# A change to a kernel

A Trainium2 kernel in raw Bass. Each change is traced through the code before it is run; then its result is given, and at the end why.

## The inputs

From the reference program:

~~~python
kernel_name = 'mk_macaron_d2_jaxref_r8_7416b0'
~~~

The reference program's inputs, by name, type and shape:

~~~text
L0_attn_x: float32 [4, 1024, 128]
L0_attn_Wq: float32 [128, 128]
L0_attn_bq: float32 [128]
L0_attn_Wk: float32 [128, 128]
L0_attn_bk: float32 [128]
L0_attn_Wv: float32 [128, 128]
L0_attn_bv: float32 [128]
L0_attn_Wo: float32 [128, 128]
L0_attn_bo: float32 [128]
L0_attn_projection: float32 [16, 32, 8]
L0_ffn_expert_sel: float32 [32, 128]
L0_ffn_keys: float32 [32, 128, 64]
L0_ffn_values: float32 [32, 64, 128]
L1_attn_P_q: float32 [16, 128, 64]
L1_attn_P_k: float32 [16, 128, 64]
L1_attn_P_v: float32 [16, 128, 64]
L1_attn_P_o: float32 [16, 128, 64]
L1_ffn_Wg: float32 [128, 8]
L1_ffn_W1: float32 [8, 128, 512]
L1_ffn_b1: float32 [8, 512]
L1_ffn_W2: float32 [8, 512, 128]
L1_ffn_b2: float32 [8, 128]
~~~

## The kernel

This version passes the check below. Parts that the changes do not touch are left out, as marked.

~~~python
from contextlib import ExitStack
from dataclasses import dataclass
from typing import Callable
import concourse.bass as bass
from concourse import mybir
F32 = mybir.dt.float32
F32R = mybir.dt.float32r
BF16 = mybir.dt.bfloat16
I32 = mybir.dt.int32
U32 = mybir.dt.uint32
ALU = mybir.AluOpType
ACT = mybir.ActivationFunctionType
AX = mybir.AxisListType
P = 128
BATCH, SEQ = 4, 1024
T = BATCH * SEQ
NT = T // P
BT = 4
BLK = BT * P
NB = T // BLK
LN_EPS = 1e-5
E0, F0, TOP0 = 32, 64, 4
NF0 = E0 * F0 // P
H0, HD0, FEAT0 = 16, 8, 32
# ... lines 25 to 41 left out
ROWS = E1 * REGION + BLK
# ... lines 43 to 46 left out
class Stage:
    S: dict
    tensor: Callable
    scalar: Callable
    vector: Callable
# ... lines 52 to 57 stand in the diff
    vector: Callable
def build(nc, I, out):
    top = ExitStack()
# ... lines 61 to 73 stand in the diff
    w32_mem = ExitStack()
# ... lines 75 to 78 left out
    hg = sb("hg", [P, 2, BLK], F32)
# ... lines 80 to 84 left out
    HID = 5
    hidden = raw_flat[:, 0:HID * BLK].rearrange("p (s n) -> p s n", n=BLK)
# ... lines 87 to 90 left out
    later = sb("later", [P, T], F32, later_mem)
# ... lines 92 to 94 left out
    ident = sb("ident", [P, P], F32)
    before = sb("before", [P, P], BF16)
# ... lines 97 to 100 left out
    sel32 = sb("sel32", [P, E0], F32)
# ... lines 102 to 105 left out
    kept_nb, kept_rs = sb("kept_nb", [P, NT], F32), sb("kept_rs", [P, NT], F32)
# ... lines 107 to 119 left out
    xn = ed[:, 0]
    oT = ed[:, 1].rearrange("p t d -> p (t d)")
    psum = top.enter_context(nc.psum_tensor("psum", [P, 8, BLK], F32))
    def bank(k):
        return psum[:, k, :]
    def tiles(k):
        return psum[:, k, :].rearrange("p (t d) -> p t d", t=BT)
    def blk(i, n=BLK):
        return bass.ds(i * n, n)
    def spread_gates(pe, dst, i):
        for t in range(BT):
            one = gate[:, bass.ds(i * BT + t, 1), :].rearrange("p a e -> p (a e)")
            for c in range(P // E0):
                last = pe.matmul(dst[c * E0:(c + 1) * E0, t * P:(t + 1) * P], one, ident[:], start=True, stop=True)
        return last
# ... lines 135 to 140 left out
    def ln_step(e, i, k, step, xn_ready, nt=BT):
        xn = ed[:].rearrange("p k t d -> p (k t) d")
# ... lines 143 to 188 left out
        for _ in range(3):
# ... lines 190 to 208 left out
    def split_pe(pe, S, beside=None):
# ... lines 210 to 223 left out
    wo0 = sb("wo0", [P, P], F32, scope)
# ... lines 225 to 251 left out
    k_sum, k_root, rn = (sb(n, [P, BT * H0], F32, scope) for n in ("k_sum", "k_root", "rn"))
    q_norm, q_den, q_num = sb("q_norm", [P, 2, BLK], F32, scope), sb("q_den", [P, BLK], F32, scope), sb("q_num", [P, BLK], F32, scope)
# ... lines 254 to 259 left out
    f_dnh, f_dnl, f_dn = wreg[:, 2, :], wreg[:, 3, :], w32[:, 2, :]
    NV = H1 * DK
    q_h, q_l, k_h, k_l = (wreg[:, 2 + k // 2, (k % 2) * NV:(k % 2 + 1) * NV] for k in range(4))
    v_h, v_l = (wreg[:, 0, k * NV:(k + 1) * NV] for k in range(2))
    o_dn = w32[:, 1, 0:NV]
    def dealt(w):
        return w.rearrange("p (j k e) -> p j k e", j=NF0, e=E0)
    def setup():
        XL = 4
        x_load, w_load, p_load = [sem(f"x_load{k}") for k in range(XL)], sem("w_load"), sem("p_load")
# ... lines 270 to 275 left out
        S = {n: sem("op_" + n) for n in names}
# ... lines 277 to 279 left out
        B_X, B_L, B_P, B_M, B_W, B_V = (0, 1), (2, 3), 4, 5, 6, 7
        HALF = NB // 2
        gtok, left = choice_rooms()
        xT = later[:]
        weights = ((dealt(f_uph), dealt(f_upl), rawU[:].rearrange("p e (j k) -> p j k e", j=NF0)),
                   (f_dnh.rearrange("p (j d) -> p j d", j=NF0), f_dnl.rearrange("p (j d) -> p j d", j=NF0), rawD[:]),
                   (w0[:, 0], w0[:, 1], rawA[:]))
# ... lines 287 to 429 left out
            def normalise(i):
                act.wait_ge(S["set"], i // HALF + 1)
                wait_past(act, S["xT_done"], i - 1)
                for t in range(BT):
                    at = i * BT + t
                    last = act.activation(ed[:, i % 2, t, :], x[:, at, :], ACT.Identity, bias=kept_nb[:, at:at + 1],
                                          scale=kept_rs[:, at:at + 1])
                last.then_inc(S["xn_ready"], 1)
# ... lines 438 to 441 left out
            def squash(i):
                act.wait_ge(S["logit_done"], i + 1)
                wait_past(act, S["gate_set"], i - ROOMS + 1)
                act.activation(gtok[i % ROOMS][:, :, 0:E0], bank(B_L[i % 2])[:, 0:P].rearrange("p (t e) -> p t e", t=BT), ACT.Sigmoid
                               ).then_inc(S["gate_in"], 1)
# ... lines 447 to 492 left out
        def choose(dve, k, parts=(0, 1, 2)):
            if 0 in parts:
                dve.wait_ge(S["gate_in"], k + 1)
            choose_gates(dve, k, S, gtok[k % ROOMS], left, parts)
        def late_dve(dve, i, j):
            if CHOSEN + i < NB and j in (6, 8, 10):
                choose(dve, CHOSEN + i, (j // 2 - 3,))
# ... lines 500 to 533 left out
    GW = E0 + 8 - TOP0
    ROOMS, CHOSEN = 3, 5
    FILL = -1.0
    def product3(pe, dst, wh, wl, i, start=True, stop=True):
# ... lines 538 to 540 left out
    def wait_past(e, semaphore, count):
        if not isinstance(count, int) or count > 0:
            e.wait_ge(semaphore, count)
    def choice_rooms():
        some = row[:].rearrange("p s c w -> p (s c w)")
        rooms = [some[:, a * BT * GW:(a + 1) * BT * GW].rearrange("p (t e) -> p t e", t=BT) for a in range(ROOMS + 1)]
        return rooms[:ROOMS], rooms[ROOMS]
    def choose_gates(dve, k, S, gtok, left, parts=(0, 1, 2)):
# ... lines 549 to 563 left out
            dve.tensor_tensor(gate[:, blk(k, BT), :], gtok[:, :, 0:E0], left[:, :, 0:E0], ALU.subtract).then_inc(S["gate_set"], 1)
# ... lines 565 to 573 left out
    RAW_AT = 2 * P
# ... lines 575 to 605 left out
        raw = found[:, RAW_AT:RAW_AT + BT * E1].rearrange("p (t e) -> p t e", t=BT)
# ... lines 607 to 657 left out
        at = i * BT + t
        last = act.activation(row_of(i)[:, t, :, 0:P], x[:, at:at + 1, :].to_broadcast([P, 2, P]), ACT.Identity,
                              bias=kept_nb[:, at:at + 1], scale=kept_rs[:, at:at + 1])
# ... lines 661 to 777 left out
        act.activation(raw_q, raw_q, ACT.Copy, scale=-LOGIT_SCALE).then_inc(H["q_scaled"], 1)
# ... lines 779 to 797 left out
    MOE_AT = 7
# ... lines 799 to 817 left out
    def gated(ph, ahead, choose_late, nf, up, dn, scale):
        names = ["up_done", "g_done", "g_copied", "hg_done", "hi_done", "lo_dve", "lo_pool", "dn_done", "oT_ready",
                 "back_done", "added", "xn_ready", "xT_done", "xh_done", "xl_done", "step", "blanked"]
        S = {n: sem(f"{ph}_{n}") for n in names}
        B_UP, B_G, B_OUT, B_BACK, B_XT = (0, 1, 3), 2, (4, 7), 5, 6
# ... lines 823 to 850 left out
        def next_xT(pe, i):
            pe.wait_ge(S["xn_ready"], i + 1)
            wait_past(pe, S["xl_done"], i)
            for t in range(BT):
                last = pe.transpose(tiles(B_XT)[:, t, :], xn[:, t, :], ident[:])
            last.then_inc(S["xT_done"], 1)
        def next_high(act, i):
            act.wait_ge(S["xT_done"], i + 1)
            act.activation(xh[:, blk(i)], bank(B_XT), ACT.Copy).then_inc(S["xh_done"], 1)
        def add_residual(dve, i):
            dve.wait_ge(S["back_done"], i + 1)
            xb = x[:, blk(i, BT), :]
            dve.tensor_tensor(xb, xb, tiles(B_BACK), ALU.add).then_inc(S["added"], 1)
        def normalise(dve, i, k):
            if k == 0:
                dve.wait_ge(S["added"], i + 1)
            if k == LN_STEPS - 1 and i > 0:
                dve.wait_ge(S["xT_done"], i)
            ln_step(dve, i, k, S["step"], S["xn_ready"])
        def next_low(dve, i):
            dve.wait_ge(S["xh_done"], i + 1)
            dve.tensor_tensor(xl[:, blk(i)], bank(B_XT), xh[:, blk(i)].bitcast(F32),
                              ALU.subtract).then_inc(S["xl_done"], 1)
        def late_pe(pe):
            next_xT(pe, NB - 1)
        def late_act(act):
            next_high(act, NB - 1)
        def late_dve(dve, n):
            if n == 0:
                add_residual(dve, NB - 1)
            elif n <= LN_STEPS:
                normalise(dve, NB - 1, n - 1)
            elif n == LN_STEPS + 1:
                next_low(dve, NB - 1)
        def tensor(pe):
# ... lines 886 to 898 left out
            def down_product(i, j, at, odd):
                n = i * nf + j
                s = j % SLOTS
                dst = bank(B_OUT[odd])
# ... lines 903 to 937 left out
        def scalar(act):
            def copy_gates(i):
                act.wait_ge(S["g_done"], i + 1)
                wait_past(act, S["hg_done"], (i - 1) * nf)
                act.activation(r[:, i % 2, :], bank(B_G), ACT.Copy).then_inc(S["g_copied"], 1)
# ... lines 943 to 1002 left out
        def gpsimd(pool):
            def low(i, j, first):
# ... lines 1005 to 1008 left out
                pool.tensor_tensor(hl[:, j % SLOTS, :], kept[n % len(kept)], hh[:, j % SLOTS, :].bitcast(F32),
                                   ALU.subtract).then_inc(S["lo_pool"], 1)
# ... lines 1011 to 1015 left out
        def sync(sp):
# ... lines 1017 to 1023 stand in the diff
        if first:
# ... lines 1025 to 1030 stand in the diff
        gtok, left = (r[:, a, 0:BT * GW].rearrange("p (t e) -> p t e", t=BT) for a in range(2))
        B_UP, B_G, B_OUT, B_TURN, B_R = (0, 1, 2), 3, (4, 7), 5, 6
# ... lines 1033 to 1053 left out
        def col(w, j):
# ... lines 1055 to 1060 stand in the diff
                last.then_inc(S["routed"], 1)
            def gates_of(i):
                wait_past(pe, S["g_copied"], i)
                if first:
                    pe.wait_ge(S["gate_set"], i + 1)
                else:
                    pe.wait_ge(ahead["p_kept"], i // (NB // BATCH) + 1)
                spread_gates(pe, bank(B_G), i).then_inc(S["g_done"], 1)
# ... lines 1069 to 1080 stand in the diff
                pe.wait_ge(S["oT_ready"], k + 1)
                wait_past(pe, S["xT_copied"], k)
                if first:
                    pe.wait_ge(S["gate_in"], min(k + 2, NB))
# ... lines 1085 to 1087 left out
            def turn_x(k):
                pe.wait_ge(S["added"], k + 1)
# ... lines 1090 to 1100 left out
            def count(k):
                pe.wait_ge(S["pick_step"], COUNT_AT * (k + 1))
                chosen = m16[:, :, blk(k, BT)].rearrange("p (c e) t -> p e c t", c=2)
                w = 2 * E1 * BT
# ... lines 1105 to 1119 stand in the diff
                    if first and j == ROUTE and i < NB - 1:
                        route(i + 1)
# ... lines 1122 to 1134 left out
            pe.wait_ge(S["g_copied"], NB)
            count_all(pe, S)
        def scalar(act):
# ... lines 1138 to 1144 stand in the diff
                act.activation(oT, bank(B_OUT[k % 2]), ACT.Copy, scale=scale).then_inc(S["oT_ready"], 1)
            def copy_xT(k):
                act.wait_ge(S["xT_done"], k + 1)
                wait_past(act, S["logit_done"], k)
                act.activation(xT, bank(B_TURN), ACT.Copy).then_inc(S["xT_copied"], 1)
            def squash(i):
                act.wait_ge(S["routed"], i + 1)
# ... lines 1152 to 1164 stand in the diff
                        squash(i + 1)
                    for k in blocks_at(i, j, COPY):
                        copy_xT(k)
                    for k in blocks_at(i, j, ROOT):
                        deviation(act, k, S)
# ... lines 1170 to 1176 left out
            if first:
                act.wait_ge(M["split"], E1)
                act.wait_ge(S["gate_set"], NB)
# ... lines 1180 to 1184 left out
        def vector(dve):
            def apply_gates(i, j):
                n = i * nf + j
                dve.wait_ge(S["up_done"], n + 1)
# ... lines 1189 to 1195 stand in the diff
                    last = dve.tensor_tensor(out, raw, gates_now, ALU.mult)
                last.then_inc(S["hid_done"], 1)
            def add_residual(k):
                dve.wait_ge(S["back_done"], k + 1)
                xb = x[:, blk(k, BT), :]
                dve.tensor_tensor(xb, xb, tiles(B_TURN), ALU.add).then_inc(S["added"], 1)
# ... lines 1202 to 1204 left out
            def choose(i, parts=(0, 1, 2)):
# ... lines 1206 to 1216 stand in the diff
                        apply_gates(i, j)
                    if i == 0 and closing:
                        closing.vector(dve, j)
# ... lines 1220 to 1237 left out
            dve.tensor_tensor(L, L, kept_rs[:].unsqueeze(2).to_broadcast([P, NT, E1]), ALU.mult).then_inc(S["logits_scaled"], 1)
            positions(dve, S)
        def gpsimd(pool):
            def paced(k, m):
                return min(nf * (k + 1) + PLACE + 2 + m * nf // 8, NB * nf)
            if first:
                moe_low(pool, M, 0)
            else:
                pool.wait_ge(ahead["blanked"], 16 * (ROWS // BLK))
            for k in range(NB):
# ... lines 1248 to 1253 stand in the diff
        def sync(sp):
            if first:
                moe_load(sp, M)
                sp.wait_ge(S["dn_done"], NB * nf)
                heads_load(sp, H, S)
        S["heads"] = H
        return Stage(S, tensor, scalar, vector, gpsimd, sync)
    UNROLL = SEQ // BLK
    KVN = P + 1 + HPC
    NORMS = 8
    def measure_step(dve, k, n, S):
# ... lines 1265 to 1294 left out
    def deviation(act, k, S):
        act.wait_ge(S["step"], NORMS * k + 2)
        act.activation(rs[:], mv[:, :, 1], ACT.Sqrt, bias=ln_eps[:]).then_inc(S["root"], 1)
# ... lines 1298 to 1303 left out
    def linear_kv(ahead, late):
        names = ("kv_done", "f_done", "biased", "squared", "reduced", "rooted", "n_set", "inv", "spread", "scaled", "f_ready", "cleared",
                 "sums_done", "fin_step", "y_ready", "turned", "kept", "summed", "ks_read", "w_load")
        S = {n: sem(f"a0_{n}") for n in names}
        B_F, B_KV, B_X, B_T = (0, 1, 2), (3, 4), (5, 6), 7
# ... lines 1309 to 1315 left out
        STEPS = NB + UNROLL + 2
# ... lines 1317 to 1385 left out
        def sync(sp):
            sp.wait_ge(ahead["dn_done"], NB * NF0)
            values = I["L0_ffn_values"].rearrange("e (j k) d -> k e j d", j=NF0)
            for k in range(P // E0):
                sp.dma_start(f_dn.rearrange("p (j d) -> p j d", j=NF0)[k * E0:(k + 1) * E0], values[k]
                             ).then_inc(S["w_load"], 16)
            sp.wait_ge(S["w_load"], 16 * (P // E0))
# ... lines 1393 to 1425 left out
            dve.tensor_scalar(kv_flat[:, b, :], bank(B_T)[:, 2 * P:2 * P + 2], YAT_EPS, None, ALU.mult).then_inc(S["ks_read"], 1)
        def end_pe(pe, i):
# ... lines 1428 to 1432 left out
        def end_dve(dve, i):
# ... lines 1434 to 1438 left out
        def vector(dve):
            def bias(i, a):
# ... lines 1441 to 1486 left out
            for i in range(NB + 2):
# ... lines 1488 to 1520 left out
                for b in batch_at(i, KEEP):
                    if b < BATCH - 1:
                        keep(dve, b)
                for b in batch_at(i, SPREAD):
                    if b < BATCH - 2:
                        spread_dve(dve, b)
# ... lines 1527 to 1541 stand in the diff
                product3(pe, bank(B_Q), w0[:, 0, 0], w0[:, 1, 0], i).then_inc(S["q_done"], 1)
# ... lines 1543 to 1550 left out
            def attend(i, k):
                if k == 0:
                    pe.wait_ge(S["relu_done"], NCH * (i + 1))
                    wait_past(pe, S["num_set"], i)
# ... lines 1555 to 1560 left out
                last.then_inc(S["den_done" if k else "num_done"], 1)
# ... lines 1562 to 1611 stand in the diff
                wait_past(act, S["nn_done"], i)
                act.activation(q_sq, bank(B_Q), ACT.Square, bias=bcol[:, 0:1]).then_inc(S["squared"], 1)
            def root(i):
                act.wait_ge(S["nn_done"], i + 1)
                wait_past(act, S["n_set"], i)
                act.activation(q_raw, bank(B_Q), ACT.Sqrt).then_inc(S["rooted"], 1)
            def features(i, c):
                n = i * NCH + c
                act.wait_ge(S["s_done"], n + 1)
# ... lines 1621 to 1664 stand in the diff
                dve.wait_ge(S["num_done"], i + 1)
                wait_past(dve, S["o_ready"], i)
                dve.scalar_tensor_tensor(q_num[:], q_norm[:, i % 2, :], kv_flat[:, i // UNROLL, 0:1], bank(B_NUM), ALU.mult, ALU.add
                                         ).then_inc(S["num_set"], 1)
            def denominator(i):
                dve.wait_ge(S["den_done"], i + 1)
                wait_past(dve, S["d_turned"], i)
                dve.scalar_tensor_tensor(q_den[:], q_norm[:, i % 2, :], kv_flat[:, i // UNROLL, 1:2], bank(B_DEN), ALU.mult, ALU.add
                                         ).then_inc(S["den_step"], 1)
# ... lines 1674 to 1718 stand in the diff
        S = {n: sem(f"{ph}_{n}") for n in names}
        for n in ("x_load", "to_load", "y_sent"):
            S[n] = [sem(f"{ph}_{n}{a}") for a in range(2)]
        return S
    def moe_experts(S, before):
# ... lines 1724 to 1726 left out
        xb = xl[:, 0:4 * BLK].rearrange("p (a k n) -> p a k n", a=2, k=2)
        x_in = row[:].rearrange("p s c w -> p (s c w)")[:, 0:2 * BLK].rearrange("p (a t d) -> p a t d", a=2, t=BT)
        y_row = ed
        gates = gate[:].rearrange("p t e -> p (t e)")
        hid = [r[:, 0, :], r[:, 1, :], gates[:, 0:BLK], gates[:, BLK:]]
        yT = hg[:, 0, :]
        B_UP, B_OUT, B_BACK, B_XT = (0, 1, 2, 3), (4, 7), 5, 6
# ... lines 1734 to 1752 left out
        def sync(sp):
            def rows_from(sp, b):
                first = sp.value_load(row_at[0:1, bass.ds(b.n + 1, 1)], min_val=0, max_val=ROWS - BLK)
                return rows[bass.ds(first, BLK), :].rearrange("(t p) w -> p t w", p=P)
            def one(b):
# ... lines 1758 to 1771 left out
        def tensor(pe):
# ... lines 1773 to 1779 left out
            def up(b, j):
# ... lines 1781 to 1786 left out
                dst, cols = bank(B_UP[j]), slice(j * P, (j + 1) * P)
# ... lines 1788 to 1791 left out
            def down(b, j):
# ... lines 1793 to 1797 left out
                dst, cols = bank(B_OUT[b.odd]), slice(j * P, (j + 1) * P)
# ... lines 1799 to 1809 left out
            def one(b):
# ... lines 1811 to 1844 left out
            def next_high(b):
                act.wait_ge(S["xt_done"], b.n + 1)
                if b.past(2):
                    act.wait_ge(S["up_done"], (b.n - 1) * Q)
                act.activation(xb[:, b.odd, 0], bank(B_XT), ACT.Copy).then_inc(S["xh_done"], 1)
# ... lines 1850 to 1891 left out
            def next_low(b):
                dve.wait_ge(S["xh_done"], b.n + 1)
                dve.tensor_tensor(xb[:, b.odd, 1], bank(B_XT), xb[:, b.odd, 0].bitcast(F32), ALU.subtract
                                  ).then_inc(S["xl_done"], 1)
# ... lines 1896 to 1952 left out
    def moe_combine(before, S, beside=None):
        final = beside is None
        B_XT = (4, 5, 6, 7)
# ... lines 1956 to 1963 left out
        def sync(sp):
            for a in range(2):
                sp.wait_ge(before["y_sent"][a], 16 * BT * ((SPARSE + 1 - a) // 2))
            for i in range(NB):
                wait_past(sp, S["added"], i - AHEAD + 1)
                sp.dma_start(slots[:, 0, i % AHEAD], answers_v[:, 0, blk(i, BT), :]).then_inc(y_in[i % AHEAD], 16)
                sp.dma_start(slots[:, 1, i % AHEAD], answers_v[:, 1, blk(i, BT), :]).then_inc(y_in[i % AHEAD], 16)
# ... lines 1971 to 1984 left out
            def normalise(i):
                for t in range(BT):
                    at = i * BT + t
                    last = act.activation(normal[:, at, :], x[:, at, :], ACT.Identity, bias=v_all[:, at:at + 1],
                                          scale=y_all[:, at:at + 1])
                last.then_inc(S["xn_act"], 1)
# ... lines 1991 to 2049 left out
            def normalise(i):
                for t in range(BT):
                    at = i * BT + t
                    last = dve.tensor_scalar(normal[:, at, :], x[:, at, :], aggr[:, at, 0:1], y_all[:, at:at + 1],
                                             ALU.subtract, ALU.mult)
                last.then_inc(S["xn_dve"], 1)
# ... lines 2056 to 2067 left out
        def gpsimd(pool):
            for i in range(0 if final else NB):
                pool.wait_ge(S["summed"], i + 1)
                xb = x[:, blk(i, BT), :]
                pool.tensor_tensor(xb, xb, slots[:, 0, i % AHEAD], ALU.add).then_inc(S["added"], 1)
# ... lines 2073 to 2082 left out
    def softmax_diagonal(split, used):
        names = ("projected", "out_act", "out_dve", "k_hi", "k_lo", "q_hi", "q_lo", "multiplied", "scored", "mx_done", "diag_in",
                 "exp_done", "own_turned", "arg_set", "all_exp", "inverted", "p_set", "p_kept", "blanked")
        S = {n: sem(f"a1_{n}") for n in names}
# ... lines 2087 to 2169 left out
        def sync(sp):
            blank_rows(sp, S["blanked"])
# ... lines 2172 to 2279 left out
        def end_pe(pe, j):
# ... lines 2281 to 2286 left out
        def end_dve(dve, j):
# ... lines 2288 to 2351 left out
        opening = Beside(open_pe, open_act, open_dve)
        closing = Beside(end_pe, end_act, end_dve)
        return Stage(S, tensor, scalar, vector, gpsimd, sync), opening, closing
    whole = sb("whole", [P, E1], I32)
# ... lines 2356 to 2397 stand in the diff
        split["y_in"] = [sem(f"m0c_y_in{a}") for a in range(4)]
# ... lines 2399 to 2409 stand in the diff
        combine_2 = moe_combine(experts_2.S, last)
# ... lines 2411 to 2416 stand in the diff
                softmax.sync(sp)
                sort_2.sync(sp)
                experts_2.sync(sp)
# ... lines 2420 to 2425 stand in the diff
                softmax.tensor(pe)
                sort_2.tensor(pe)
                experts_2.tensor(pe)
# ... lines 2429 to 2434 stand in the diff
                softmax.scalar(act)
                sort_2.scalar(act)
                experts_2.scalar(act)
# ... lines 2438 to 2443 stand in the diff
                softmax.vector(dve)
                sort_2.vector(dve)
                experts_2.vector(dve)
# ... lines 2447 to 2452 stand in the diff
                softmax.gpsimd(pool)
# ... lines 2454 to 2462 stand in the diff
        'L1_attn_P_k', 'L1_attn_P_v', 'L1_attn_P_o', 'L1_ffn_Wg', 'L1_ffn_W1', 'L1_ffn_b1', 'L1_ffn_W2', 'L1_ffn_b2']
_OUTS = [((BATCH, SEQ, P), 'float32')]
# ... lines 2465 to 2480 left out
~~~

## The check

Each version is built for the chip and then run in the instruction-level simulator with its race detector on. The run must end, and the outputs must be finite and agree with the reference within bounds. A version can fail by a data race, a semaphore race, a deadlock, NaN or inf, wrong values, a read of memory that it has not written, or a refusal by the build. The simulator fills memory that was never written with NaN and refuses most reads of bytes that still belong to an earlier tile. The race detector takes semaphore waits and drains, with what follows from them, as order. Queue order serves between TensorE's matmuls and transposes, except in the row-tile case below; on another engine it does not order a compute instruction's write after an earlier compute instruction's read, whatever the distance. It also counts as data races, when nothing orders them, two engines on one PSUM bank and 32-partition quadrant, reads included; two matmuls from different row tiles of one tiling mode into one bank and quadrant; and two Pool instructions in which different Q7 cores both read or both write the same 16 partitions, the cores being counted from each operand's start partition. A wait on an engine's compute instruction covers its earlier compute instructions. Most reads of SBUF or PSUM bytes last written under another tensor's name are refused, padding included.

## Change 1, to the kernel above

~~~diff
--- before.py
+++ after.py
@@ -52,6 +52,14 @@
     gpsimd: Callable
     sync: Callable
 @dataclass
+class Gates:
+    S: dict
+    route: Callable
+    squash: Callable
+    choose: Callable
+    spread: Callable
+    copy: Callable
+@dataclass
 class Beside:
     tensor: Callable
     scalar: Callable
@@ -61,13 +69,12 @@
     def sb(name, shape, dt, stack=top):
         return stack.enter_context(nc.sbuf_tensor(name, shape, dt))
     held = []
+    free = []
     def sem(name):
+        if free:
+            return free.pop()
         held.append(nc.alloc_semaphore(name))
         return held[-1]
-    def end_phase():
-        nc.clear_and_free_semaphores(list(held))
-        nc.all_engine_barrier()
-        held.clear()
     x = sb("x", [P, NT, P], F32)
     xh = sb("xh", [P, T], F32R)
     xl = sb("xl", [P, T], F32R)
@@ -1017,7 +1024,7 @@
             sp.wait_ge(ahead["consts"], 2)
             blank_rows(sp, S["blanked"])
         return Stage(S, tensor, scalar, vector, gpsimd, sync), Beside(late_pe, late_act, late_dve)
-    def sorted_ffn(ph, nf, up, dn, relu, scale, first=False, ahead=None, closing=None):
+    def sort_sems(ph, first):
         names = ("up_done", "g_done", "g_copied", "hid_done", "dn_done", "oT_ready", "back_done", "added", "step", "root", "scaled",
                  "xT_done", "xT_copied", "logit_done", "r_init", "pick_step", "place_step", "counted", "filled", "tagged", "spaced", "all_counted",
                  "end_step", "logits_scaled", "pos_step", "listed", "sorted", "exp_done")
@@ -1025,6 +1032,29 @@
             names += ("routed", "gate_in", "cleared", "max_done", "top_set", "rest_set", "gate_set")
         S = {n: sem(f"{ph}_{n}") for n in names}
         S["sent"] = [sem(f"{ph}_sent{a}") for a in range(2)]
+        return S
+    def first_gates(S):
+        rooms, left = choice_rooms()
+        gtok = rooms[0]
+        def route(pe, dst):
+            for t in range(BT):
+                last = pe.matmul(dst[:, t * E0:(t + 1) * E0], later[:, blk(t, P)], sel32[:], start=True, stop=True)
+            last.then_inc(S["routed"], 1)
+        def squash(act, src):
+            act.wait_ge(S["routed"], 1)
+            act.activation(gtok[:, :, 0:E0], src[:, 0:P].rearrange("p (t e) -> p t e", t=BT), ACT.Sigmoid).then_inc(S["gate_in"], 1)
+        def choose(dve, parts):
+            if 0 in parts:
+                dve.wait_ge(S["gate_in"], 1)
+            choose_gates(dve, 0, S, gtok, left, parts)
+        def spread(pe, dst):
+            pe.wait_ge(S["gate_set"], 1)
+            spread_gates(pe, dst, 0).then_inc(S["g_done"], 1)
+        def copy(act, src):
+            act.wait_ge(S["g_done"], 1)
+            act.activation(hg[:, 1, :], src, ACT.Copy).then_inc(S["g_copied"], 1)
+        return Gates(S, route, squash, choose, spread, copy)
+    def sorted_ffn(S, nf, up, dn, relu, scale, first=False, ahead=None, closing=None, weights=None, used=()):
         H, M = (heads_sems(), moe_sems()) if first else (None, None)
         ROUTE, SQUASH, CHOICE = 9, 10, (11, 12, 13)
         GATES_AT = nf - 2 if first else nf - 3
@@ -1055,6 +1085,7 @@
             return w[:, j * P:(j + 1) * P]
         def tensor(pe):
             def route(i):
+                pe.wait_ge(ahead["xl_done"], i + 1)
                 wait_past(pe, S["xT_copied"], i - 1)
                 for t in range(BT):
                     last = pe.matmul(bank(B_TURN)[:, t * E0:(t + 1) * E0], later[:, blk(i * BT + t, P)], sel32[:], start=True, stop=True)
@@ -1069,12 +1100,16 @@
             def up_product(i, j):
                 n = i * nf + j
                 wait_past(pe, S["hid_done"], n - len(B_UP) + 1)
+                if first and j == 0:
+                    pe.wait_ge(ahead["xl_done"], i + 1)
                 product3(pe, bank(B_UP[n % len(B_UP)]), col(up[0], j), col(up[1], j), i).then_inc(S["up_done"], 1)
             def down_product(i, j):
                 n = i * nf + j
                 if j == 0:
                     wait_past(pe, S["oT_ready"], i - 1)
                 pe.wait_ge(S["hid_done"], n + 1)
+                if first and n == 0:
+                    pe.wait_ge(weights, 16 * (P // E0))
                 pe.matmul(bank(B_OUT[i % 2]), col(dn, j), hidden[:, n % HID, :], start=(j == 0), stop=(j == nf - 1)
                           ).then_inc(S["dn_done"], 1)
             def back(k):
@@ -1105,15 +1140,13 @@
                 for a, m in enumerate((before, onesb)):
                     last = pe.matmul(bank(B_R)[:, a * w:(a + 1) * w], m[:], chosen, start=True, stop=True)
                 last.then_inc(S["counted"], 1)
-            if first:
-                route(0)
             for i in range(PERIODS):
                 for j in range(nf):
                     if i < NB:
                         up_product(i, j)
                     if i == 0 and closing:
                         closing.tensor(pe, j)
-                    if i == 0 and j == 2:
+                    if not first and i == 0 and j == 2:
                         gates_of(0)
                     for k, m in behind(i, j):
                         down_product(k, m)
@@ -1138,7 +1171,7 @@
             def copy_gates(i):
                 act.wait_ge(S["g_done"], i + 1)
                 wait_past(act, S["hid_done"], (i - 1) * nf)
-                act.activation(hg[:, i % 2, :], bank(B_G), ACT.Copy).then_inc(S["g_copied"], 1)
+                act.activation(hg[:, 1 - i % 2, :], bank(B_G), ACT.Copy).then_inc(S["g_copied"], 1)
             def evacuate(k):
                 act.wait_ge(S["dn_done"], nf * (k + 1))
                 wait_past(act, S["back_done"], k)
@@ -1152,13 +1185,14 @@
                 wait_past(act, S["gate_set"], i)
                 act.activation(gtok[:, :, 0:E0], bank(B_TURN)[:, 0:P].rearrange("p (t e) -> p t e", t=BT), ACT.Sigmoid
                                ).then_inc(S["gate_in"], 1)
-            if first:
-                squash(0)
-            copy_gates(0)
+            if not first:
+                copy_gates(0)
             for i in range(PERIODS):
                 for j in range(nf):
                     if i == 0 and closing:
                         closing.scalar(act, j)
+                    if first and j == MOE_AT and i == 0:
+                        act.wait_ge(ahead["added"], NB)
                     if first and j == MOE_AT and i < E1:
                         moe_high(act, M, i)
                     if first and j == SQUASH and i < NB - 1:
@@ -1189,7 +1223,7 @@
                 if j == 0:
                     dve.wait_ge(S["g_copied"], i + 1)
                 wait_past(dve, S["dn_done"], n - HID + 1)
-                raw, gates_now, out = bank(B_UP[n % len(B_UP)]), hg[:, i % 2, :], hidden[:, n % HID, :]
+                raw, gates_now, out = bank(B_UP[n % len(B_UP)]), hg[:, 1 - i % 2, :], hidden[:, n % HID, :]
                 if relu:
                     last = dve.scalar_tensor_tensor(out, raw, 0.0, gates_now, ALU.max, ALU.mult)
                 else:
@@ -1206,11 +1240,12 @@
                 if 0 in parts:
                     dve.wait_ge(S["gate_in"], i + 1)
                     wait_past(dve, S["step"], NORMS * (i - 1))
+                    if i == 1:
+                        dve.wait_ge(ahead["step"], NORMS * NB)
                 choose_gates(dve, i, S, gtok, left, parts)
             if first:
                 dve.memset(gtok[:, :, E0:], FILL).then_inc(S["cleared"], 1)
                 dve.wait_ge(S["cleared"], 1)
-                choose(0)
             for i in range(PERIODS):
                 for j in range(nf):
                     if i < NB:
@@ -1248,6 +1283,9 @@
                 if first and k + 1 < E1:
                     moe_low(pool, M, k + 1)
                 send_rows(pool, k, S, paced)
+                if k == 0:
+                    for one in used:
+                        pool.sem_clear(one)
             if first:
                 pool.wait_ge(S["spaced"], NB)
                 apart(pool, spare_p).then_inc(S["spaced"], 1)
@@ -1527,15 +1565,34 @@
         return Stage(S, tensor, scalar, vector, gpsimd, sync), end_pe, end_dve
     feat_q = [raw_flat[:, a * NCH * BLK:(a + 1) * NCH * BLK].rearrange("p (c n) -> p c n", c=NCH) for a in range(2)]
     q_sq, r_wide, o_cols, q_raw = r[:, 0, :], r[:, 1, :], hg[:, 0, :], hg[:, 1, :]
-    def linear_q(ahead, end_pe, end_dve):
+    def linear_q(ahead, end_pe, end_dve, gates):
         names = ("q_done", "squared", "nn_done", "rooted", "n_set", "s_done", "relu_done", "num_done", "den_done", "num_set", "den_step",
                  "den_set", "d_turned", "inv", "wide", "w_turned", "o_ready", "y_done", "added", "step", "root", "scaled", "xn_ready",
-                 "xT_done", "xT_out")
+                 "xT_done", "xT_out", "xl_done")
         S = {n: sem(f"a0q_{n}") for n in names}
         B_Q, B_S, B_NUM, B_DEN, B_T, B_XT, B_Y = 0, (1, 2), 3, 4, 5, 6, 7
-        STEPS = NB + 4
+        OWN_STEPS, ROUTE_AT, CHOOSE_AT, SPREAD_AT = NB + 1, NB - 2, NB - 1, NB
         def there(i):
             return 0 <= i < NB
+        def turn_wide(pe, i):
+            pe.wait_ge(S["wide"], i + 1)
+            for t in range(BT):
+                last = pe.transpose(tiles(B_T)[:, t, :], r_wide[:, t * P:(t + 1) * P], ident[:])
+            last.then_inc(S["w_turned"], 1)
+        def project(pe, i):
+            pe.wait_ge(S["o_ready"], i + 1)
+            wait_past(pe, S["added"], i)
+            if i == 0:
+                pe.wait_ge(ahead["ks_read"], BATCH)
+            for t in range(BT):
+                last = pe.matmul(tiles(B_Y)[:, t, :], o_cols[:, t * P:(t + 1) * P], wo0[:], start=True, stop=True)
+            last.then_inc(S["y_done"], 1)
+        def next_xT(pe, i):
+            pe.wait_ge(S["xn_ready"], BT * (i + 1))
+            wait_past(pe, S["xT_out"], i)
+            for t in range(BT):
+                last = pe.transpose(tiles(B_XT)[:, t, :], xn[:, t, :], ident[:])
+            last.then_inc(S["xT_done"], 1)
         def tensor(pe):
             def query(i):
                 wait_past(pe, S["rooted"], i)
@@ -1562,50 +1619,65 @@
             def turn_den(i):
                 pe.wait_ge(S["den_set"], i + 1)
                 wait_past(pe, S["o_ready"], i)
+                if i + 1 == ROUTE_AT:
+                    pe.wait_ge(gates.S["gate_in"], 1)
+                if i + 1 == SPREAD_AT:
+                    pe.wait_ge(gates.S["g_copied"], 1)
                 for t in range(BT):
                     last = pe.transpose(tiles(B_T)[:, t, :], q_den[:, t * P:(t + 1) * P], ident[:])
                 last.then_inc(S["d_turned"], 1)
-            def turn_wide(i):
-                pe.wait_ge(S["wide"], i + 1)
-                for t in range(BT):
-                    last = pe.transpose(tiles(B_T)[:, t, :], r_wide[:, t * P:(t + 1) * P], ident[:])
-                last.then_inc(S["w_turned"], 1)
-            def project(i):
-                pe.wait_ge(S["o_ready"], i + 1)
-                wait_past(pe, S["added"], i)
-                if i == 0:
-                    pe.wait_ge(ahead["ks_read"], BATCH)
-                for t in range(BT):
-                    last = pe.matmul(tiles(B_Y)[:, t, :], o_cols[:, t * P:(t + 1) * P], wo0[:], start=True, stop=True)
-                last.then_inc(S["y_done"], 1)
-            def next_xT(i):
-                pe.wait_ge(S["xn_ready"], BT * (i + 1))
-                wait_past(pe, S["xT_out"], i)
-                for t in range(BT):
-                    last = pe.transpose(tiles(B_XT)[:, t, :], xn[:, t, :], ident[:])
-                last.then_inc(S["xT_done"], 1)
-            for i in range(STEPS):
+            for i in range(OWN_STEPS):
                 if there(i):
                     query(i)
                     features(i, 0)
                 end_pe(pe, i)
                 if there(i - 2):
-                    turn_wide(i - 2)
+                    turn_wide(pe, i - 2)
                 if there(i):
                     features(i, 1)
                     norms(i)
                     features(i, 2)
                 if there(i - 2):
-                    project(i - 2)
+                    project(pe, i - 2)
+                if i == ROUTE_AT:
+                    pe.wait_ge(S["xl_done"], 1)
+                    gates.route(pe, bank(B_T))
+                if i == SPREAD_AT:
+                    gates.spread(pe, bank(B_T))
                 if there(i - 1):
                     attend(i - 1, 0)
                     attend(i - 1, 1)
                 if there(i):
                     features(i, 3)
                 if there(i - 3):
-                    next_xT(i - 3)
+                    next_xT(pe, i - 3)
                 if there(i - 1):
                     turn_den(i - 1)
+        def late_pe(pe, j):
+            if j == 1:
+                turn_wide(pe, NB - 1)
+            if j == 3:
+                project(pe, NB - 1)
+            if j == 5:
+                next_xT(pe, NB - 2)
+            if j == 10:
+                next_xT(pe, NB - 1)
+        def widen(act, i):
+            act.wait_ge(S["inv"], i + 1)
+            wait_past(act, S["w_turned"], i)
+            act.activation(r_wide.rearrange("p (g d) -> p g d", d=HD0), rn[:].unsqueeze(2).to_broadcast([P, BT * H0, HD0]),
+                           ACT.Copy).then_inc(S["wide"], 1)
+        def normalise(act, i):
+            act.wait_ge(S["scaled"], i + 1)
+            wait_past(act, S["xT_done"], i)
+            for t in range(BT):
+                at = i * BT + t
+                act.activation(xn[:, t, :], x[:, at, :], ACT.Identity, bias=kept_nb[:, at:at + 1],
+                               scale=kept_rs[:, at:at + 1]).then_inc(S["xn_ready"], 1)
+        def next_high(act, i):
+            act.wait_ge(S["xT_done"], i + 1)
+            act.activation(xh[:, blk(i)], bank(B_XT), ACT.Copy)
+            act.activation(later[:, blk(i)], bank(B_XT), ACT.Copy).then_inc(S["xT_out"], 1)
         def scalar(act):
             def square(i):
                 act.wait_ge(S["q_done"], i + 1)
@@ -1621,44 +1693,65 @@
                 wait_past(act, S["den_done"], i - 1)
                 act.activation(feat_q[i % 2][:, c, :], bank(B_S[n % len(B_S)]), ACT.Relu, bias=bp_cols[:, c:c + 1]
                                ).then_inc(S["relu_done"], 1)
-            def widen(i):
-                act.wait_ge(S["inv"], i + 1)
-                wait_past(act, S["w_turned"], i)
-                act.activation(r_wide.rearrange("p (g d) -> p g d", d=HD0), rn[:].unsqueeze(2).to_broadcast([P, BT * H0, HD0]),
-                               ACT.Copy).then_inc(S["wide"], 1)
-            def normalise(i):
-                act.wait_ge(S["scaled"], i + 1)
-                wait_past(act, S["xT_done"], i)
-                for t in range(BT):
-                    at = i * BT + t
-                    act.activation(xn[:, t, :], x[:, at, :], ACT.Identity, bias=kept_nb[:, at:at + 1],
-                                   scale=kept_rs[:, at:at + 1]).then_inc(S["xn_ready"], 1)
-            def next_high(i):
-                act.wait_ge(S["xT_done"], i + 1)
-                act.activation(xh[:, blk(i)], bank(B_XT), ACT.Copy)
-                act.activation(later[:, blk(i)], bank(B_XT), ACT.Copy).then_inc(S["xT_out"], 1)
-            for i in range(STEPS):
+            for i in range(OWN_STEPS):
                 if there(i - 2):
-                    widen(i - 2)
+                    widen(act, i - 2)
                 if there(i):
                     square(i)
                     features(i, 0)
                     features(i, 1)
                 if there(i - 4):
-                    next_high(i - 4)
+                    next_high(act, i - 4)
                 if there(i):
                     root(i)
                     features(i, 2)
+                if i == ROUTE_AT:
+                    gates.squash(act, bank(B_T))
+                if i == SPREAD_AT:
+                    act.wait_ge(S["n_set"], NB)
+                    gates.copy(act, bank(B_T))
                 if there(i - 3):
                     deviation(act, i - 3, S)
-                    normalise(i - 3)
+                    normalise(act, i - 3)
                 if there(i):
                     features(i, 3)
+        def late_act(act, j):
+            if j == 0:
+                widen(act, NB - 1)
+            if j == 1:
+                next_high(act, NB - 3)
+            if j == 2:
+                deviation(act, NB - 2, S)
+            if j == 4:
+                normalise(act, NB - 2)
+            if j == 6:
+                next_high(act, NB - 2)
+                deviation(act, NB - 1, S)
+            if j == 9:
+                normalise(act, NB - 1)
+            if j == 11:
+                next_high(act, NB - 1)
         def gpsimd(pool):
             for i in range(NB):
                 pool.wait_ge(S["rooted"], i + 1)
                 wait_past(pool, S["den_set"], i - 1)
                 pool.tensor_scalar(q_norm[:, i % 2, :], q_raw, NORM_EPS, None, ALU.add).then_inc(S["n_set"], 1)
+        def inverse(dve, i):
+            dve.wait_ge(S["d_turned"], i + 1)
+            wait_past(dve, S["wide"], i)
+            dve.reciprocal(rn[:], bank(B_T).rearrange("p (g d) -> p g d", d=HD0)[:, :, 0]).then_inc(S["inv"], 1)
+        def quotient(dve, i):
+            dve.wait_ge(S["num_set"], i + 1)
+            dve.wait_ge(S["w_turned"], i + 1)
+            wait_past(dve, S["y_done"], i)
+            dve.tensor_tensor(o_cols, q_num[:], bank(B_T), ALU.mult).then_inc(S["o_ready"], 1)
+        def add_residual(dve, i):
+            dve.wait_ge(S["y_done"], i + 1)
+            xb = x[:, blk(i, BT), :]
+            dve.tensor_tensor(xb, xb, tiles(B_Y), ALU.add).then_inc(S["added"], 1)
+        def next_low(dve, i):
+            dve.wait_ge(S["xT_out"], i + 1)
+            dve.tensor_tensor(xl[:, blk(i)], later[:, blk(i)], xh[:, blk(i)].bitcast(F32), ALU.subtract).then_inc(S["xl_done"], 1)
         def vector(dve):
             def numerator(i):
                 dve.wait_ge(S["n_set"], i + 1)
@@ -1674,45 +1767,67 @@
                 dve.wait_ge(S["den_step"], 2 * i + 1)
                 dve.scalar_tensor_tensor(q_den[:], q_norm[:, i % 2, :], DEN_MIN, q_den[:], ALU.mult, ALU.max).then_inc(S["den_set"], 1)
                 apart(dve, spare_v).then_inc(S["den_step"], 1)
-            def inverse(i):
-                dve.wait_ge(S["d_turned"], i + 1)
-                wait_past(dve, S["wide"], i)
-                dve.reciprocal(rn[:], bank(B_T).rearrange("p (g d) -> p g d", d=HD0)[:, :, 0]).then_inc(S["inv"], 1)
-            def quotient(i):
-                dve.wait_ge(S["num_set"], i + 1)
-                dve.wait_ge(S["w_turned"], i + 1)
-                wait_past(dve, S["y_done"], i)
-                dve.tensor_tensor(o_cols, q_num[:], bank(B_T), ALU.mult).then_inc(S["o_ready"], 1)
-            def add_residual(i):
-                dve.wait_ge(S["y_done"], i + 1)
-                xb = x[:, blk(i, BT), :]
-                dve.tensor_tensor(xb, xb, tiles(B_Y), ALU.add).then_inc(S["added"], 1)
-            def next_low(i):
-                dve.wait_ge(S["xT_out"], i + 1)
-                dve.tensor_tensor(xl[:, blk(i)], later[:, blk(i)], xh[:, blk(i)].bitcast(F32), ALU.subtract)
-            for i in range(STEPS):
+            for i in range(OWN_STEPS):
                 end_dve(dve, i)
                 if there(i - 2):
-                    inverse(i - 2)
+                    inverse(dve, i - 2)
                 if there(i - 3):
-                    add_residual(i - 3)
+                    add_residual(dve, i - 3)
                     for k in range(2):
                         measure_step(dve, i - 3, k, S)
+                if i == CHOOSE_AT:
+                    dve.wait_ge(S["step"], NORMS * (i - 3) + 2)
+                    gates.choose(dve, (0,))
                 if there(i - 2):
-                    quotient(i - 2)
+                    quotient(dve, i - 2)
                 if there(i - 3):
                     measure_step(dve, i - 3, 2, S)
+                if i == CHOOSE_AT:
+                    gates.choose(dve, (1,))
                 if there(i - 4):
-                    next_low(i - 4)
+                    next_low(dve, i - 4)
+                if i == CHOOSE_AT:
+                    gates.choose(dve, (2,))
                 if there(i - 3):
                     for k in range(3, NORMS):
                         measure_step(dve, i - 3, k, S)
                 if there(i - 1):
                     numerator(i - 1)
                     denominator(i - 1)
+        def late_dve(dve, j):
+            if j == 0:
+                inverse(dve, NB - 1)
+                add_residual(dve, NB - 2)
+                for k in range(2):
+                    measure_step(dve, NB - 2, k, S)
+            if j == 2:
+                quotient(dve, NB - 1)
+                measure_step(dve, NB - 2, 2, S)
+                next_low(dve, NB - 3)
+            if j == 3:
+                for k in range(3, 6):
+                    measure_step(dve, NB - 2, k, S)
+            if j == 4:
+                for k in range(6, NORMS):
+                    measure_step(dve, NB - 2, k, S)
+            if j == 5:
+                add_residual(dve, NB - 1)
+                for k in range(2):
+                    measure_step(dve, NB - 1, k, S)
+            if j == 6:
+                measure_step(dve, NB - 1, 2, S)
+            if j == 7:
+                next_low(dve, NB - 2)
+                for k in range(3, 5):
+                    measure_step(dve, NB - 1, k, S)
+            if j == 8:
+                for k in range(5, NORMS):
+                    measure_step(dve, NB - 1, k, S)
+            if j == 12:
+                next_low(dve, NB - 1)
         def sync(sp):
             pass
-        return Stage(S, tensor, scalar, vector, gpsimd, sync)
+        return Stage(S, tensor, scalar, vector, gpsimd, sync), Beside(late_pe, late_act, late_dve)
     def experts_sems(ph):
         names = ("up_done", "act_done", "hi_done", "lo_done", "dn_done", "xt_done", "xh_done", "xl_done", "w_up", "w_dn",
                  "b1_set", "b2_set", "oT_ready", "back_done", "y_out", "spaced", "weight_step", "weighted")
@@ -2356,42 +2471,17 @@
     iota8 = sb("iota8", [P, E1], F32)
     ffn = dict(nf=NF0, up=(f_uph, f_upl), scale=0.5)
     heads = dict(nf=NF2, up=(v_h, v_l), scale=1.0)
-    def first_half():
+    def program():
         opening, choose_late = setup()
         ffn_1, late = gated("f0", opening.S, choose_late, dn=(f_dnh, f_dnl), **ffn)
         keys, end_pe, end_dve = linear_kv(ffn_1.S, late)
-        queries = linear_q(keys.S, end_pe, end_dve)
-        with nc.Block() as block:
-            @block.sync
-            def _(sp):
-                opening.sync(sp)
-                ffn_1.sync(sp)
-                keys.sync(sp)
-            @block.gpsimd
-            def _(pool):
-                opening.gpsimd(pool)
-                ffn_1.gpsimd(pool)
-                keys.gpsimd(pool)
-                queries.gpsimd(pool)
-            @block.tensor
-            def _(pe):
-                opening.tensor(pe)
-                ffn_1.tensor(pe)
-                keys.tensor(pe)
-                queries.tensor(pe)
-            @block.scalar
-            def _(act):
-                opening.scalar(act)
-                ffn_1.scalar(act)
-                keys.scalar(act)
-                queries.scalar(act)
-            @block.vector
-            def _(dve):
-                opening.vector(dve)
-                ffn_1.vector(dve)
-                keys.vector(dve)
-                queries.vector(dve)
-    def second_half():
+        over = list(held)
+        sort_S = sort_sems("f1", True)
+        began = len(held)
+        queries, q_late = linear_q(keys.S, end_pe, end_dve, first_gates(sort_S))
+        over += held[began:]
+        sort = sorted_ffn(sort_S, dn=f_dn, relu=True, first=True, ahead=queries.S, closing=q_late, weights=keys.S["w_load"], used=over, **ffn)
+        free.extend(over)
         names = ("scaled", "summed", "added", "step", "measured", "gathered", "root", "shifted", "xn_act", "xn_dve", "xT_done", "xh_done",
                  "xl_done")
         split = {n: sem("m0c_" + n) for n in names}
@@ -2399,11 +2489,10 @@
         E = experts_sems("m0e")
         used = [one for n, k in E.items() if n != "y_sent" for one in (k if isinstance(k, list) else [k])] + split["y_in"]
         E2 = dict(E, y_sent=[sem(f"m1e_y_sent{a}") for a in range(2)])
-        sort = sorted_ffn("f1", dn=f_dn, relu=True, first=True, **ffn)
         experts_of = moe_experts(E, sort.S)
-        softmax, opening, closing = softmax_diagonal(split, used)
-        combine = moe_combine(experts_of.S, split, opening)
-        sort_2 = sorted_ffn("a1o", dn=o_dn, relu=False, ahead=softmax.S, closing=closing, **heads)
+        softmax, unit_first, closing = softmax_diagonal(split, used)
+        combine = moe_combine(experts_of.S, split, unit_first)
+        sort_2 = sorted_ffn(sort_sems("a1o", False), dn=o_dn, relu=False, ahead=softmax.S, closing=closing, **heads)
         experts_2 = moe_experts(E2, sort_2.S)
         last = {n: sem("m1c_" + n) for n in ("summed", "added", "stored")}
         last["y_in"] = split["y_in"]
@@ -2411,6 +2500,10 @@
         with nc.Block() as block:
             @block.sync
             def _(sp):
+                opening.sync(sp)
+                ffn_1.sync(sp)
+                keys.sync(sp)
+                queries.sync(sp)
                 sort.sync(sp)
                 experts_of.sync(sp)
                 combine.sync(sp)
@@ -2420,6 +2513,10 @@
                 combine_2.sync(sp)
             @block.tensor
             def _(pe):
+                opening.tensor(pe)
+                ffn_1.tensor(pe)
+                keys.tensor(pe)
+                queries.tensor(pe)
                 sort.tensor(pe)
                 experts_of.tensor(pe)
                 combine.tensor(pe)
@@ -2429,6 +2526,10 @@
                 combine_2.tensor(pe)
             @block.scalar
             def _(act):
+                opening.scalar(act)
+                ffn_1.scalar(act)
+                keys.scalar(act)
+                queries.scalar(act)
                 sort.scalar(act)
                 experts_of.scalar(act)
                 combine.scalar(act)
@@ -2438,6 +2539,10 @@
                 combine_2.scalar(act)
             @block.vector
             def _(dve):
+                opening.vector(dve)
+                ffn_1.vector(dve)
+                keys.vector(dve)
+                queries.vector(dve)
                 sort.vector(dve)
                 experts_of.vector(dve)
                 combine.vector(dve)
@@ -2447,6 +2552,10 @@
                 combine_2.vector(dve)
             @block.gpsimd
             def _(pool):
+                opening.gpsimd(pool)
+                ffn_1.gpsimd(pool)
+                keys.gpsimd(pool)
+                queries.gpsimd(pool)
                 sort.gpsimd(pool)
                 experts_of.gpsimd(pool)
                 combine.gpsimd(pool)
@@ -2454,9 +2563,7 @@
                 sort_2.gpsimd(pool)
                 experts_2.gpsimd(pool)
                 combine_2.gpsimd(pool)
-    first_half()
-    end_phase()
-    second_half()
+    program()
     top.close()
 _INS = ['L0_attn_x', 'L0_attn_Wq', 'L0_attn_bq', 'L0_attn_Wk', 'L0_attn_bk', 'L0_attn_Wv', 'L0_attn_bv', 'L0_attn_Wo',
         'L0_attn_bo', 'L0_attn_projection', 'L0_ffn_expert_sel', 'L0_ffn_keys', 'L0_ffn_values', 'L1_attn_P_q',
~~~

### Trace

1. The diff, in order.
- A `Gates` record is added. `sem` now pops from `free`, and `end_phase` (clear plus all-engine barrier) is removed.
- `sort_sems` is split out. `first_gates` routes, squashes, chooses, spreads and copies block 0, using `choice_rooms()` and `hg[:, 1]`.
- Sort tensor: `route` and `up_product` wait on `ahead["xl_done"]` at `i + 1`. The first down product waits on `weights`. `route(0)` is removed.
- Sort scalar and vector: the `hg` slot becomes `1 - i % 2`, and waits on `ahead["added"]` and `ahead["step"]` are added.
- Sort pool: at `k == 0`, after `send_rows`, every semaphore in `used` is cleared.
- `linear_q`: `STEPS` becomes `OWN_STEPS = 9`, the rest moves to late functions, `xl_done` is added, and block 0's gates use bank 5.
- `program`: one Block holds both halves. `over` is built, passed as `used`, then put in `free`.

2. The removed barrier ordered the first sort against the queries. Does `up_product(0, 0)` overwrite bank 0 while ScalarE's `root(7)` reads it? `turn_den(7)` has `i + 1 == SPREAD_AT` (8) and waits for `g_copied` 1. ScalarE waits `n_set` 8 before `gates.copy`, and Pool's eighth `n_set` follows `rooted` 8. TensorE is therefore behind the last read of bank 0. Banks 1 and 2 held features 28 to 31, whose reads end at `relu_done` 32, awaited in `attend(7, 0)`. Both close.

3. Is bank 5 shared safely? Route is issued at i=6 after `project(4)`. The bank's earlier content was `turn_wide(4)`, read by `quotient(4)`, and `project(4)` waits `o_ready` 5. `turn_den(5)` then waits `gate_in` 1, so squash has read the bank. At i=8, spread follows `project(6)` and `o_ready` 7, and `turn_den(7)` waits `g_copied` 1. The bank closes.

4. `hg`: `gates.copy` writes `hg[:, 1]`, which is `q_raw`, after `n_set` 8, so Pool has read its last value. `apply_gates(0, j)` reads `1 - 0 = 1`, which matches. Block 1 goes to slot 0, which is `o_cols`. Its last use is `project(7)` at j=3, and TensorE issues the gates of block 1 near j = nf - 2 = 14 before ScalarE copies them. A matmul stream completes in program order per the Trainium skill's page "TensorE: Matmul & The Clock Gate". The slots agree.

5. `hidden` shares `raw_flat` with `feat_q`. `apply_gates(0, 0)` waits `up_done` 1, and that product comes after `attend(7, 1)` on TensorE, so those reads are finished. Bank 4 (`B_DEN`) becomes `B_OUT[0]`, and `down_product(0, 0)` waits `hid_done` 1, after VectorE's denominator instruction. Closed.

6. Late queue order. Does some wait in period 0 precede its own producer? At j=0 ScalarE widens 7 after VectorE's `inverse(7)`. TensorE turns at j=1, VectorE forms the quotient at j=2, TensorE projects at j=3, and VectorE adds at j=5. ScalarE's `deviation(7)` is at j=6, and `normalise(7)` at j=9 follows VectorE's steps at j=8. TensorE transposes at j=10, ScalarE copies at j=11, and VectorE forms `xl` 7 at j=12. ScalarE's wait for `added` 8 is at j=7, after the addition at j=5. No cycle shows. The `xl_done` count reaches 8 in period 0.

7. The fill columns of `rooms[0]` and the bodies of `choose_gates` and `send_rows` are left out. Nothing is concluded from them.

8. Which semaphores are in `over`? `over = list(held)` takes opening, `gated` and `linear_kv`. `sort_S` is then allocated and excluded by `began = len(held)`. `linear_q` follows, and `over += held[began:]` takes every `a0q_` semaphore, among them `a0q_xl_done`. `free` is still empty then, so all of these are in `held`. The same object serves as `ahead["xl_done"]` through `ahead=queries.S`.

9. When is it cleared? Pool runs `for k in range(NB)`, calls `send_rows(pool, 0, S, paced)`, then `for one in used: pool.sem_clear(one)`. `paced(0, m)` is 16 + PLACE + 2 + 2m, capped at 128. With m from 0 to 7 it is 18 + PLACE up to 32 + PLACE. Block 0's sending thus ends around period 2 or 3 of 8. Which semaphore it is compared with is left out.

10. Who waits afterwards? `up_product(i, 0)` runs `pe.wait_ge(ahead["xl_done"], i + 1)` for every i in 0..7 when `first`. `route(i + 1)` waits for `i + 2` up to i=6. First trip: 1, met by `next_low(0)` at i=4 of the queries. Middle trip: `up_product(4, 0)` needs 5. Last trip: `up_product(7, 0)` needs 8. The increments are eight in all, the last at j=12 of period 0. After the clear the value is 0 and nothing in the printed code raises it again during this sort. The list goes to `free` for later stages, whose instructions come after the sort in each queue.

11. Could TensorE be past every such wait when Pool clears? `up_product(7, 0)` is product 112, and `hid_done` through `wait_past(pe, S["hid_done"], n - 2)` keeps TensorE within two or three products of VectorE. Pool's pace for k=0 reaches only the forties or so, and later blocks have their own paces up to 128. Nothing holds the clear until the last route. A TensorE wait for 4 or 5 therefore meets 0 and stays.

12. Do the other consumers survive the clear? `weights` is awaited only at n=0, `ahead["added"]` only at i=0, and `ahead["step"]` only for `choose(1)` in period 0. Those are past. Only `xl_done` is awaited in later periods.

13. Weighing. The clear of `a0q_xl_done` is also unordered with TensorE's later waits, so a semaphore-race report is the alternative. The waits before the clear are plausibly covered by the paced count, while the next one after it can never be met. TensorE would stop at about period 3, VectorE would stop for want of `up_done`, and the rest follow. The forecast is a hang, with the semaphore race second.

Verdict before the run: it deadlocks (chance of passing: 6 in 100).

### Result

The version failed with a semaphore race.

~~~text
SemaphoreRace: Pool (I-19013) clears semaphore 238:a0q_xl_done from 8 to 0 and is not ordered after PE (I-3313)'s wait for it >= 4, which this update can make false again: on hardware the wait may pass before that, after it, or never.
~~~

## Trying a fix

Steps 8 to 11 and 13 found it: Pool's `sem_clear` takes `a0q_xl_done` from 8 to 0, unordered after TensorE's wait for 4. All its waits must precede block 0's clear; one wait for `NB` at `up_product(1, 0)` covers every later block without keeping another semaphore.

~~~diff
--- before.py
+++ after.py
@@ -1086,5 +1086,6 @@
         def tensor(pe):
             def route(i):
-                pe.wait_ge(ahead["xl_done"], i + 1)
+                if i == 1:
+                    pe.wait_ge(ahead["xl_done"], i + 1)
                 wait_past(pe, S["xT_copied"], i - 1)
                 for t in range(BT):
@@ -1101,6 +1102,6 @@
                 n = i * nf + j
                 wait_past(pe, S["hid_done"], n - len(B_UP) + 1)
-                if first and j == 0:
-                    pe.wait_ge(ahead["xl_done"], i + 1)
+                if first and j == 0 and i < 2:
+                    pe.wait_ge(ahead["xl_done"], NB if i else 1)
                 product3(pe, bank(B_UP[n % len(B_UP)]), col(up[0], j), col(up[1], j), i).then_inc(S["up_done"], 1)
             def down_product(i, j):
~~~

The last wait now stands before product 16, ahead of Pool's pace for block 0, at least `18 + PLACE`. It adds no cycle: that product already waits for `hid_done` 14, and VectorE forms `xl` 7 between its twelfth and thirteenth apply calls. Later reads follow this wait in TensorE's queue. `xl_done` is last in `over`, so the earlier clears probably passed. Reuse of the freed semaphores and the left-out contents of the gate room remain risks. Chance of passing: 77 in 100.

The patched version passed the check.

The pass confirms that ending the `xl_done` waits at product 16 removes the race (not run on a chip). The patch cures the fault and gives up no overlap: `hid_done` 14 already implied `xl` 7. `apply_gates(0, 12)` and `apply_gates(0, 13)` are the "twelfth and thirteenth" calls by index, the thirteenth and fourteenth by count. That Pool's clear is ordered after the wait before product 16 rests on left-out lines, the body of `send_rows` and the value of `PLACE`; only the pass bears it out.

## Why change 1 failed

The rule is in the message: a clear must be ordered after any wait that it could make false again. Before the change, `end_phase` cleared the first half's semaphores between the two blocks, followed by an all-engine barrier, and the sort had no wait on `xl_done`.

A chip would be at risk: a late wait would meet 0 with no increment left.

The trace in hindsight. Steps 8 to 11 reached the cause. Step 13 went wrong by ranking "a hang, with the semaphore race second". It treated the stop as the first event and the missing order as only an alternative. It also took the waits before the clear as plausibly covered by the paced count, and supposed that only the next one would fail; the message reports that the clear is not ordered after the wait for 4.

Step 11 had already written "Nothing holds the clear until the last route", which is the race itself. The check lists a semaphore race as a failure of its own, beside a deadlock. A TensorE stuck at 0 can arise only after `pool.sem_clear(one)` has executed, and a clear that is not ordered after a wait TensorE has already passed, here the wait for 4, is a fault at that moment. Here that puts the race first. Step 11 also picked "4 or 5" as a wait that meets 0. The message shows a wait for 4 merely unordered with the clear and does not say that it was stuck.

The trace named no separate second fault. The hang it described, from late waits on a cleared semaphore, is absent from the patched version, which has none of those late waits.

To carry over. When a change clears semaphores in mid-kernel for reuse, list every remaining wait on each one that counts on the old increments, and find what orders the clear after all of them. If that order is missing for a wait that may already have passed when the clear executes, forecast the semaphore race ahead of the hang that could follow the clear.
